# A change to a kernel

A Trainium2 kernel in raw Bass. Each change is traced through the code before it is run; then its result is given, and at the end why.

## The inputs

The reference program's inputs, by name, type and shape:

~~~text
L0_attn_x: float32 [4, 512, 128]
L0_attn_w_qkv: float32 [128, 384]
L0_attn_w_proj: float32 [128, 128]
L0_ffn_Wg: float32 [8, 128, 128]
L0_ffn_Wu: float32 [8, 128, 128]
L0_ffn_Wd: float32 [8, 128, 128]
L0_ffn_Wr: float32 [128, 8]
L0_ffn_temperature: float32 [1]
L1_attn_Wq: float32 [128, 128]
L1_attn_bq: float32 [128]
L1_attn_Wk: float32 [128, 128]
L1_attn_bk: float32 [128]
L1_attn_Wv: float32 [128, 128]
L1_attn_bv: float32 [128]
L1_attn_Wo: float32 [128, 128]
L1_attn_bo: float32 [128]
L1_ffn_router_w: float32 [32, 128]
L1_ffn_router_bias: float32 [32]
L1_ffn_gate_w: float32 [32, 128, 128]
L1_ffn_up_w: float32 [32, 128, 128]
L1_ffn_down_w: float32 [32, 128, 128]
L1_ffn_sgate_w: float32 [512, 128]
L1_ffn_sup_w: float32 [512, 128]
L1_ffn_sdown_w: float32 [128, 512]
~~~

## The kernel

This version passes the check below. Parts that the changes do not touch are left out, as marked.

~~~python
import math
from contextlib import ExitStack
import numpy as np
import concourse.bass as bass
from concourse import mybir
F32 = mybir.dt.float32
F32R = mybir.dt.float32r
U32 = mybir.dt.uint32
I32 = mybir.dt.int32
ALU = mybir.AluOpType
ACT = mybir.ActivationFunctionType
AX = mybir.AxisListType.X
P = 128
class Signal:
    def __init__(self, sem, step=1):
        self.sem, self.step, self.base = sem, step, 0
        self.inc = sem, step
    def __call__(self, n):
        return self.sem, self.base + n * self.step
    def ends(self, n):
        self.base += n * self.step
def build(nc, a, out):
    B, S, D = a["x"].shape
    T = B * S
    NT = T // P
    TB = S // P
    GW = 4 * P
    NG = T // GW
    PE, DVE, SCL, POOL, SP = nc.tensor, nc.vector, nc.scalar, nc.gpsimd, nc.sync
    with ExitStack() as ctx:
        def sb(name, shape, dt=F32, scope=ctx):
            return scope.enter_context(nc.sbuf_tensor(name, shape, dt))
# ... lines 33 to 35 left out
        bank = [banks[:, n, :] for n in range(8)]
        x = sb("x", [P, NT, D])
        ROW = D + 8
# ... lines 39 to 47 left out
        ones, before = sb("ones", [P, P]), sb("before", [P, P])
# ... lines 49 to 60 left out
        for g in range(NG):
            SP.dma_start(x[:, 4 * g:4 * g + 4, :], xr[:, 4 * g:4 * g + 4, :]).then_inc(*x_loaded[g].inc)
# ... lines 63 to 73 left out
        wq1, wk1, wv1, wo1 = (load_small(n, [D, D], a[n]) for n in ("Wq", "Wk", "Wv", "Wo"))
# ... lines 75 to 122 left out
        def DV(instruction):
            instruction.then_inc(*dve_chain.inc)
            links["dve"] += 1
            DVE.wait_ge(*dve_chain(links["dve"]))
# ... lines 127 to 130 left out
        def keep_busy(n, b):
            for _ in range(n):
                PE.matmul(b[:, 0:3 * D], ident[:, :], wqkv[:, :], start=True, stop=True)
        var_ready, rstd_ready, xn_ready = signal("var_ready"), signal("rstd_ready"), signal("xn_ready")
        xT_transposed, xT_ready = signal("xT_transposed"), signal("xT_ready")
        def ln_dve(updated):
            def statistics(g):
                ts = range(4 * g, 4 * g + 4)
                DVE.wait_ge(*updated[g])
# ... lines 140 to 145 left out
                DVE.tensor_scalar(rstd[:, 4 * g:4 * g + 4], mv[:, 4 * g:4 * g + 4, 1], 1e-5, None, ALU.add).then_inc(*var_ready.inc)
            def normalise(g):
                DVE.wait_ge(*rstd_ready(g + 1))
                if g == 0 and xT_transposed.base:
                    DVE.wait_ge(*xT_transposed(0))
                for t in range(4 * g, 4 * g + 4):
                    last = DVE.tensor_scalar(xn[:, t, :], x[:, t, :], mv[:, t, 0:1], rstd[:, t:t + 1], ALU.subtract, ALU.mult)
                last.then_inc(*xn_ready.inc)
# ... lines 154 to 160 left out
            yield NG - 1
        def ln_pool():
            for g in range(NG):
                r = rstd[:, 4 * g:4 * g + 4]
# ... lines 165 to 172 stand in the diff
                b = bank[6 + g % 2]
                PE.wait_ge(*xn_ready(g + 1))
                PE.wait_ge(*updated[g])
                if g > 1:
                    PE.wait_ge(*xT_ready(g - 1))
# ... lines 178 to 184 stand in the diff
            for g in range(NG):
                SCL.wait_ge(*xT_transposed(g + 1))
                SCL.copy(xnT[:, g * GW:(g + 1) * GW], bank[6 + g % 2][:, :]).then_inc(*xT_ready.inc)
                yield g
        def ln_ends():
            for s in (var_ready, rstd_ready, xn_ready, xT_transposed, xT_ready):
                s.ends(NG)
        x_high, x_low = sb("x_high", [P, T], F32R), sb("x_low", [P, T], F32R)
        class Expert:
            def __init__(self, name, scope=ctx):
                self.w = sb(f"w{name}", [P, 3, P], F32, scope)
                self.high, self.low = (sb(f"w_{n}{name}", [P, 2, P], F32R, scope) for n in ("high", "low"))
        kept = [Expert(f"{n}") for n in range(4)]
# ... lines 198 to 200 left out
        x_high_ready, x_low_ready = signal("x_high_ready"), signal("x_low_ready")
# ... lines 202 to 204 left out
        gate_done, up_done, down_done = signal("gate_done"), signal("up_done"), signal("down_done")
        silu_done, hidden_done, added = signal("silu_done"), signal("hidden_done"), signal("added")
        logits_done, logits_read = signal("logits_done"), signal("logits_read")
        route_exp_in, route_exp_done = signal("route_exp_in"), signal("route_exp_done")
        r = {n: sb(f"r_{n}", [P, NT, 32]) for n in ("a", "b", "c", "d")}
        top = sb("top", [P, NT, 8])
# ... lines 211 to 239 left out
        class FFN0:
            E, W = 8, Wr0
# ... lines 242 to 311 left out
        NE, TOPK, SHARED = 32, 4, 4
# ... lines 313 to 318 left out
        def clear_sorted_rows():
            for c in range(NE * T // (16 * P)):
                SP.dma_start(sorted_rows[c * 16 * P:(c + 1) * 16 * P, :].rearrange("(p r) w -> p r w", r=16),
                             zeros[:, :].unsqueeze(1).broadcast_to([P, 16, ROW])).then_inc(*zeroed.inc)
# ... lines 323 to 328 left out
        def parts_of(home):
            flat, taken = home[:, :, :].rearrange("p e c -> p (e c)").bitcast(F32), [0]
            def part(*shape):
                start = taken[0]
                taken[0] += math.prod(shape)
                piece = flat[:, start:taken[0]]
# ... lines 335 to 346 left out
        sp_register = [SP.alloc_register(f"sp_row{n}") for n in range(8)]
        z, hot, product, mask = (r[n] for n in "abcd")
        def product3(ps, expert, n, cols):
            PE.matmul(ps, expert.high[:, n, :], x_high[:, cols], start=True, stop=False)
# ... lines 351 to 361 stand in the diff
                self.spread32 = product[0:32, :, :].rearrange("p t e -> p (t e)")[:, 0:2 * P].rearrange("p (c j) -> p c j", j=P)
                self.diagonal = hot[:, :, :].rearrange("p t e -> p (t e)")[:, 0:3 * P].rearrange("p (c j) -> p c j", j=P)
                self.chosen, self.opened = own_sb("chosen", [P, NE]), own_sb("opened", [P, NE])
# ... lines 365 to 371 stand in the diff
            def scalar_split(self, g):
                cols = slice(g * GW, (g + 1) * GW)
                SCL.wait_ge(*up_done(self.first // NG * (g + 1)))
                SCL.wait_ge(*xT_ready(self.groups + g + 1))
                SCL.copy(x_high[:, cols], xnT[:, cols]).then_inc(*x_high_ready.inc)
            def scalar_exp(self, g):
                zg = z[:, 4 * g:4 * g + 4, :]
                SCL.wait_ge(*route_exp_in(self.ins + g + 1))
                SCL.activation(zg, zg, ACT.Exp).then_inc(*route_exp_done.inc)
            def pool_rstd(self, g):
                rg = rstd[:, 4 * g:4 * g + 4]
                POOL.wait_ge(*var_ready(self.groups + g + 1))
                POOL.tensor_tensor(rg, rg, mhalf[:, 4 * g:4 * g + 4], ALU.pow).then_inc(*rstd_ready.inc)
            def pool_dispatch(self, g, part):
                POOL.wait_ge(*rows_ready(g + 1))
                for t in range(4):
                    POOL.indirect_dma_start(sorted_rows, bass.IndirectOffsetOnAxis(self.row_of[:, g, 4 * part + t:4 * part + t + 1], 0),
                                            rows_x[:, 4 * g + t, :], None).then_inc(*dispatched.inc)
            def vector_group(self, g, updated):
                ts, ids = range(4 * g, 4 * g + 4), slice(4 * g, 4 * g + 4)
                DVE.wait_ge(*updated[g])
# ... lines 393 to 398 left out
                DVE.tensor_scalar(rstd[:, ids], mv[:, ids, 1], 1e-5, None, ALU.add).then_inc(*var_ready.inc)
                yield "variance"
                DVE.wait_ge(*rstd_ready(self.groups + g + 1))
                for t in ts:
                    last = DVE.tensor_scalar(xn[:, t, :], x[:, t, :], mv[:, t, 0:1], rstd[:, t:t + 1], ALU.subtract, ALU.mult)
                last.then_inc(*xn_ready.inc)
# ... lines 405 to 416 stand in the diff
                DV(DVE.tensor_reduce(out=rg, in_=zg, axis=AX, op=ALU.add))
                DV(DVE.reciprocal(rg, rg))
                DV(DVE.tensor_tensor(zg, zg, spread, ALU.mult))
                for t in ts:
                    last = DVE.max(out=top[:, t, :], in_=z[:, t, :])
                DV(last)
                for t in ts:
                    last = DVE.max_index(out=topi[:, t, :], in_max=top[:, t, :], in_values=z[:, t, :])
# ... lines 425 to 433 left out
                DVE.tensor_reduce(out=mask[:, ids, :].rearrange("p t e -> p (t e)"),
                                  in_=hot[:, :, :].rearrange("p (n t) e -> p (t e) n", n=TOPK), axis=AX, op=ALU.add).then_inc(*mask_ready.inc)
# ... lines 436 to 451 left out
            def tensor_transposes(self, g):
                PE.wait_ge(*xn_ready(self.groups + g + 1))
                PE.wait_ge(*xT_ready(self.groups + g))
                for t in range(4):
                    last = PE.transpose(bank[6][:, t * P:(t + 1) * P], xn[:, 4 * g + t, :], ident[:, :])
                last.then_inc(*xT_transposed.inc)
            def tensor_logits(self, g):
                PE.wait_ge(*xT_ready(self.groups + g + 1))
                if g:
                    PE.wait_ge(*rows_ready(g))
                for t in range(4):
                    cols = slice((4 * g + t) * P, (4 * g + t + 1) * P)
                    last = PE.matmul(bank[7][:, t * NE:(t + 1) * NE], xnT[:, cols], Wr1[:, :], start=True, stop=True)
                last.then_inc(*logits_done.inc)
            def tensor_rank(self, g):
                PE.wait_ge(*mask_ready(g + 1))
                rank = bank[7][:, P:2 * P]
                m = mask[:, 4 * g:4 * g + 4, :].rearrange("p t e -> p (t e)")
                PE.matmul(rank, before[:, :], m, start=True, stop=False, skip_group_check=True)
                if g:
                    PE.wait_ge(*rows_ready(g))
                    PE.matmul(rank, ones[:, :], self.so_far[:, g, :].unsqueeze(1).broadcast_to([P, 4, NE]),
                              start=False, stop=False, skip_group_check=True)
                for t in range(3):
                    last = PE.matmul(rank[:, (t + 1) * NE:P], ones[:, :], mask[:, 4 * g + t, :].unsqueeze(1).broadcast_to([P, 3 - t, NE]),
                                     start=False, stop=t == 2, skip_group_check=True)
                last.then_inc(*rank_mm.inc)
            def vector_tables(self):
# ... lines 480 to 508 left out
            def tensor_tables(self):
                PE.wait_ge(*rows_ready(NG))
                PE.matmul(bank[7][0:32, 0:1], self.so_far[:, NG, :], ones[:, 0:1], start=True, stop=True).then_inc(*count_mm.inc)
                PE.wait_ge(*tiles_ready(1))
                PE.matmul(bank[7][:, 0:64], self.spread32[:, 1, :], upto[:, :], start=True, stop=True)
                PE.matmul(bank[7][:, 64:96], self.spread32[:, 0, :], ident[0:32, 0:32], start=True, stop=True).then_inc(*upto_mm.inc)
                PE.wait_ge(*spread_ready(1))
                PE.matmul(bank[7][:, 0:3 * P], ones[:, :], self.diagonal[:, :, :].rearrange("p c j -> p (c j)"),
                          start=True, stop=True).then_inc(*spread_mm.inc)
            def scalar_shared(self, s):
                SCL.wait_ge(*gate_done(s + 1))
                if s > 1:
                    SCL.wait_ge(*hidden_done(s - 1))
                SCL.activation(sg[s % 2][:, :], bank[s % 2][:, :], ACT.Silu).then_inc(*silu_done.inc)
            def vector_shared(self, s):
                DVE.wait_ge(*silu_done(s + 1))
                DVE.wait_ge(*up_done(s + 1))
                if s > 1:
                    DVE.wait_ge(*down_done(s - 1))
                DVE.tensor_tensor(hT[s % 2][:, :], sg[s % 2][:, :], bank[2 + s % 2][:, :], ALU.mult).then_inc(*hidden_done.inc)
            def vector_shared_add(self, g):
                xg = x[:, 4 * g:4 * g + 4, :]
                DVE.wait_ge(*down_done(self.first + 4 * g + 4))
                DVE.scalar_tensor_tensor(out=xg, in0=bank[4 + g % 2][:, :].rearrange("p (j d) -> p j d", d=D), scalar=0.5,
                                         in1=xg, op0=ALU.mult, op1=ALU.add).then_inc(*shared_added.inc)
            def vector_weights(self):
                w, total = wtab[:, :, 0:TOPK], red["b"][:, :]
                DV(DVE.tensor_reduce(out=total, in_=top[:, :, 0:TOPK], axis=AX, op=ALU.add))
                DV(DVE.tensor_scalar(total, total, 1e-12, None, ALU.max))
                DV(DVE.reciprocal(total, total))
                DV(DVE.tensor_scalar(total, total, 0.5, None, ALU.mult))
                DV(DVE.tensor_tensor(w, top[:, :, 0:TOPK], bcast(total, TOPK), ALU.mult))
            def tensor_gate_up(self, s, experts, loads):
# ... lines 542 to 545 left out
                if g == 0:
                    PE.wait_ge(*w_low_ready(loads + e + 1))
# ... lines 548 to 553 left out
            def tensor_down(self, s, experts):
                g, e = divmod(s - self.first, SHARED)
                PE.wait_ge(*hidden_done(s + 1))
                if e == 0 and g > 1:
                    PE.wait_ge(*shared_added(g - 1))
                elif e == 0 and self.first:
                    PE.wait_ge(*scaled_done(self.first - 1 + g))
                for j in range(4):
                    last = PE.matmul(bank[4 + g % 2][:, j * P:(j + 1) * P], hT[s % 2][:, j * P:(j + 1) * P], experts[e].w[:, 2, :],
# ... lines 563 to 569 stand in the diff
                h = [own_sb(f"h{p}", [P, GW]) for p in range(2)]
                y = [own_sb(f"y{p}", [P, GW]) for p in range(3)]
                back = [own_sb("back", [P, TOPK, GW]), xnT[:, :].rearrange("p (n c) -> p n c", n=TOPK)]
                def tiles_of_quad(q):
                    return min(4, TILES - 4 * q)
                def pairs(q):
                    b = 2 + 2 * (q % 2)
# ... lines 577 to 582 stand in the diff
                            SP.wait_ge(*tT_mm(q - 2))
                            SP.wait_ge(*goal_ready(q - 2))
                        if q % 2 == 0:
                            SP.load(sp_register, table[0:1, 1, 4 * q:4 * q + 8])
                        for i in range(4):
                            row = SP.snap(sp_register[4 * (q % 2) + i], min_val=0, max_val=NE * T - P)
                            SP.dma_start(tile[q % 3][:, i, :], sorted_rows[bass.ds(row, P), :]).then_inc(*tile_loaded[q % 3].inc)
                    for p in range(3):
                        SP.wait_ge(*returned[p](sum(tiles_of_quad(q) for q in range(p, QUADS, 3))))
                    for g in range(NG):
                        if g > 1:
                            SP.wait_ge(*combined(g - 1))
# ... lines 595 to 598 left out
                def pool_engine():
                    for q in range(QUADS):
                        POOL.wait_ge(*goal_ready(q + 1))
                        POOL.wait_ge(*rows_out_ready(q + 1))
                        for i in range(tiles_of_quad(q)):
                            POOL.indirect_dma_start(expert_rows, bass.IndirectOffsetOnAxis(goal[:, 4 * q + i:4 * q + i + 1], 0),
                                                    y[q % 3][:, i * P:(i + 1) * P], None).then_inc(*returned[q % 3].inc)
                def scalar_engine():
# ... lines 607 to 611 left out
                    def silu(q):
                        SCL.wait_ge(*pair_mm(q + 1))
                        SCL.wait_ge(*hidden_done(self.steps))
# ... lines 615 to 617 left out
                    def evict_hT(q):
                        SCL.wait_ge(*hrT_mm(q + 1))
                        SCL.wait_ge(*down_done(self.steps))
# ... lines 621 to 630 left out
                def vector_engine():
# ... lines 632 to 636 left out
                    def goals(q):
                        rows, js = tile[q % 3], slice(4 * q, 4 * q + 4)
# ... lines 639 to 642 left out
                        DVE.tensor_tensor(goal[:, js], part[:, :], self.spare_at[:, js], ALU.add).then_inc(*goal_ready.inc)
# ... lines 644 to 671 left out
                def tensor_engine():
# ... lines 673 to 684 left out
                    def gate_up_rows(q):
# ... lines 686 to 692 left out
                        for i in range(4):
                            ps, rows = pairs(q)[:, i, :], slice(i * P, (i + 1) * P)
# ... lines 695 to 729 left out
                done = [combined(g + 1) for g in range(NG)]
                for s in (mask_ready, rank_mm, rows_ready, shared_added, combined, sorted_low_ready):
                    s.ends(NG)
                for s in (count_mm, tiles_ready, upto_mm, spread_ready, spread_mm, table_ready):
                    s.ends(1)
                dispatched.ends(4 * TOPK * NG)
                for s in (tT_mm, t_high_ready, t_low_ready, goal_ready, pair_mm, silu_ready, hr_ready, hrT_mm, hrT_ready, rows_mm, rows_out_ready):
                    s.ends(QUADS)
                for p in range(3):
                    tile_loaded[p].ends(4 * len(range(p, QUADS, 3)))
                    returned[p].ends(sum(tiles_of_quad(q) for q in range(p, QUADS, 3)))
# ... lines 741 to 749 stand in the diff
                s.ends(loads)
            for n in range(2):
                expert_loaded[n].ends(len(range(4 * n, min(loads, 4 * n + 4))))
            route_exp_in.ends(ins)
            route_exp_done.ends(outs)
        def load_experts(experts, source, n):
            for e, expert in enumerate(experts):
                SP.dma_start(expert.w[:, :, :], source[e:e + 1, :, :, :].rearrange("o p k n -> p (o k) n")).then_inc(*expert_loaded[n].inc)
        def high_part(expert, i):
            SCL.wait_ge(*expert_loaded[i // 4](4))
            SCL.copy(expert.high[:, :, :], expert.w[:, 0:2, :]).then_inc(*w_high_ready.inc)
        def low_part(expert, i):
            POOL.wait_ge(*w_high_ready(i + 1))
            POOL.tensor_tensor(expert.low[:, :, :], expert.w[:, 0:2, :], expert.high[:, :, :], ALU.subtract).then_inc(*w_low_ready.inc)
        def ffn0(updated, outer, srt=None):
            first = not x_high_ready.base
            inner = outer.enter_context(ExitStack())
# ... lines 767 to 771 left out
            rows, STEPS = FFN0.E, NG * FFN0.E
            steps = STEPS + (4 * SHARED if srt else 0)
            fresh_loads = len(fresh)
            VECTOR = {0: ("variance",), 1: ("normalised",), 5: ("scores",), 7: ("top",), 8: ("hot",), 9: ("counted",), 11: ("rows",)}
            TRANSPOSES, LOGITS, RANK = 2, 4, 9
            COPY, SPLIT, EXP = 3, 4, 6
            def groups_at(s, after):
                g, rest = divmod(s - after, rows)
                return [g - 1] if srt and rest == 0 and 0 < g <= NG else []
            def sync_engine():
                if not first:
                    SP.wait_ge(*updated[-1])
                load_experts(fresh[0:4], a["ffn0_w"][known:known + 4, :, :, :], 0)
                load_experts(fresh[4:8], a["ffn0_w"][4:8, :, :, :] if first else a["ffn1_w"][0:4, :, :, :], 1)
                if srt:
                    for c in range(8):
                        SP.dma_start(routed.down[:, 4 * c:4 * c + 4, :], a["ffn1_w"][4 + 4 * c:8 + 4 * c, :, 2, :]
                                     .rearrange("e k n -> k e n")).then_inc(*routed.down_loaded.inc)
            def pool_engine():
                for g in ln_pool():
                    pass
                def low(g):
                    cols = slice(g * GW, (g + 1) * GW)
                    POOL.wait_ge(*x_high_ready(g + 1))
# ... lines 796 to 819 left out
            def scalar_engine():
                def split(g):
                    cols = slice(g * GW, (g + 1) * GW)
                    SCL.wait_ge(*xT_ready(g + 1))
                    SCL.copy(x_high[:, cols], xnT[:, cols]).then_inc(*x_high_ready.inc)
# ... lines 825 to 832 left out
                def scale(s):
# ... lines 834 to 836 left out
                    SCL.wait_ge(*down_done(s + 1))
# ... lines 838 to 868 left out
            def vector_engine():
# ... lines 870 to 874 left out
                DVE.wait_ge(*logits_done(NG))
                FFN0.read_logits(bank[3][:, 0:NT * rows].rearrange("p (t e) -> p t e", e=rows))
                route = FFN0.route()
                def hidden(s):
                    DVE.wait_ge(*silu_done(s + 1))
                    DVE.wait_ge(*up_done(s + 1))
                    if s > 1:
                        DVE.wait_ge(*down_done(s - 1))
                    DVE.tensor_tensor(hT[s % 2][:, :], sg[s % 2][:, :], bank[2 + s % 2][:, :], ALU.mult).then_inc(*hidden_done.inc)
                def add(s):
# ... lines 885 to 889 left out
                    DVE.tensor_tensor(xg, ys[s % 2][:, :].rearrange("p (j d) -> p j d", d=D), xg, ALU.add).then_inc(*added.inc)
                pieces = [srt.vector_group(g, [added(rows * (n + 1)) for n in range(NG)]) for g in range(NG)] if srt else []
# ... lines 892 to 917 left out
            def tensor_engine():
                def logits(g):
                    PE.wait_ge(*xT_ready(g + 1))
                    PE.wait_ge(*updated[-1])
# ... lines 922 to 924 left out
                    last.then_inc(*logits_done.inc)
# ... lines 926 to 942 left out
                def down(s):
# ... lines 944 to 951 left out
                    last.then_inc(*down_done.inc)
# ... lines 953 to 969 left out
            sync_engine()
            pool_engine()
            scalar_engine()
            vector_engine()
# ... lines 974 to 1062 stand in the diff
        R = S // M
        HALF = [slice(0, 64), slice(64, P)]
        res_done = signal("res_done")
        q_mm, k_mm, v_mm = signal("q_mm"), signal("k_mm"), signal("v_mm")
        q_ready, k_ready, v_ready = signal("q_ready"), signal("k_ready"), signal("v_ready")
        def attn0(updated, scope):
            def own(name, shape):
                return sb(name, shape, F32, scope)
# ... lines 1071 to 1120 left out
            NI = B * NK
# ... lines 1122 to 1137 left out
            def pool_engine():
# ... lines 1139 to 1161 left out
            def sync_engine():
                SP.wait_ge(*W_ready(B))
                SP.wait_ge(*KB_ready(B))
                for c in range(8):
                    if c > 1:
                        SP.wait_ge(*routed.high_ready(c - 1))
                    SP.dma_start(routed.low[:, 4 * c:4 * c + 4, :].bitcast(F32),
                                 a["ffn1_w"][4 + 4 * c:8 + 4 * c, :, 0:2, :].rearrange("e k c n -> k e (c n)")).then_inc(*routed.loaded[c % 2].inc)
            def scalar_engine():
                for g in ln_scalar():
                    pass
                SCL.wait_ge(*updated[-1])
                SCL.wait_ge(*attn0_const(1))
                for b in range(B):
                    cols = slice(b * S, (b + 1) * S)
                    SCL.wait_ge(*q_mm(b + 1))
                    SCL.mul(qT[:, cols], bank[3 * (b % 2)][:, :], HD ** -0.5).then_inc(*q_ready.inc)
# ... lines 1179 to 1249 left out
            def vector_engine():
# ... lines 1251 to 1381 left out
            def tensor_engine():
# ... lines 1383 to 1404 left out
                def scores3(i):
                    b, k, rows = item(i)
# ... lines 1407 to 1445 left out
                def values3(q):
                    PE.wait_ge(*e3t_ready(4 * q + 2))
                    PE.wait_ge(*e3t_ready(4 * q + 3))
                    for j in range(TB):
                        for i in range(4 * q, 4 * q + 4):
                            b, k, rows = item(i)
# ... lines 1452 to 1473 left out
                def times(b, X, cols, done):
# ... lines 1475 to 1479 left out
                    last.then_inc(*done.inc)
# ... lines 1481 to 1527 left out
                def output(t):
                    PE.wait_ge(*svT_ready(t + 1))
                    if t:
                        PE.wait_ge(*res_done(t))
                    PE.matmul(bank[7][:, 0:D], svT[t % 2][:, :], wproj[:, :], start=True, stop=True).then_inc(*pr_mm.inc)
# ... lines 1533 to 1543 left out
            sync_engine()
            pool_engine()
            scalar_engine()
            vector_engine()
            tensor_engine()
            done = [res_done(TB * (b + 1)) for b in range(B)]
            ln_ends()
            for signal_of_b in (q_mm, k_mm, v_mm, q_ready, k_ready, v_ready):
# ... lines 1552 to 1560 stand in the diff
            mw, sw = own("mw", [P, B * NW]), own("sw", [P, B * NW])
            bqs = own("bqs", [P, 1])
            oT = [own(f"oT{p}", [P, S]) for p in range(2)]
            ORDER = [w for w in range(0, NW, 2)] + [w for w in range(1, NW, 2)]
            SC = 1.0 / math.sqrt(8.0)
            NI = B * NW
            vw = own("vw", [P, B, (NW + 1) * D])
            qT, kT = own("qT1", [P, T]), own("kT1", [P, T])
# ... lines 1569 to 1588 stand in the diff
                        SCL.wait_ge(*ewT_mm(i - 2))
                    SCL.activation(Ew[i % 3][:, :], bank[i % 2][:, 0:P], ACT.Exp, bias=mw[:, i:i + 1],
                                   accum_out=sw[:, i:i + 1]).then_inc(*ew_ready.inc)
                def evict(i):
# ... lines 1593 to 1596 left out
                def averages(i):
                    b, n = divmod(i, NW)
                    if n != NW - 1:
                        return
                    bo, o = bank[4 + b % 2], oT[b % 2]
                    SCL.wait_ge(*ov_mm(i + 1))
                    if b > 1:
                        SCL.wait_ge(*res_done(b - 1))
# ... lines 1605 to 1629 stand in the diff
                def normalise(i):
                    e = Ew[i % 3]
                    DVE.wait_ge(*ew_ready(i + 1))
                    DV(DVE.reciprocal(sw[:, i:i + 1], sw[:, i:i + 1]))
                    DVE.tensor_scalar(e[:, :], e[:, :], sw[:, i:i + 1], None, ALU.mult).then_inc(*ew_scaled.inc)
                def residual(i):
                    b, n = divmod(i, NW)
                    if n != NW - 1:
# ... lines 1638 to 1658 stand in the diff
                        PE.wait_ge(*q_ready(b))
                        PE.wait_ge(*k_ready(b))
                    PE.matmul(bank[0][:, :], wq1[:, :], xnT[:, cols], start=True, stop=True).then_inc(*q_mm.inc)
                    PE.matmul(bank[1][:, :], wk1[:, :], xnT[:, cols], start=True, stop=True).then_inc(*k_mm.inc)
                    for g, n in ((0, 4), (1, NW - 4)):
                        bk = bank[2 + 2 * (b % 2) + g]
                        if b > 1:
                            PE.wait_ge(*v_ready(2 * b - 2))
                        for w in range(n):
# ... lines 1668 to 1673 stand in the diff
                    b, n = divmod(i, NW)
                    win = slice(b * S + ORDER[n] * 64, b * S + ORDER[n] * 64 + P)
                    if i > 1:
                        PE.wait_ge(*ew_ready(i - 1))
# ... lines 1678 to 1683 left out
                def values(i):
                    b, n = divmod(i, NW)
                    w = ORDER[n]
                    bo = bank[4 + b % 2]
# ... lines 1688 to 1690 left out
                    PE.matmul(bo[:, w * 64:w * 64 + P], vw[:, b, w * D:(w + 1) * D], EwT[i % 2][:, :],
                              start=(n == 0), stop=(n == NW - 1), skip_group_check=True).then_inc(*ov_mm.inc)
                def output(i):
# ... lines 1694 to 1723 stand in the diff
        clear_sorted_rows()
        with ExitStack() as scope:
            updated = attn0(updated, scope)
# ... lines 1727 to 1735 stand in the diff
        SP.wait_ge(*stored(1))
_X = "x wqkv wproj Wr temp WrT rbias Wq Wk Wv Wo bq bk bv bo ffn0_w ffn1_w".split()
def kernel(**inputs):
# ... lines 1739 to 1742 left out
    i = {k: _np.asarray(v) for k, v in inputs.items()}
    t = lambda w: w.transpose(0, 2, 1)
    rows = lambda w: w.reshape(4, P, w.shape[1])
# ... lines 1746 to 1767 left out
~~~

## The check

Each version is built for the chip and then run in the instruction-level simulator with its race detector on. The run must end, and the outputs must be finite and agree with the reference within bounds. A version can fail by a data race, a semaphore race, a deadlock, NaN or inf, wrong values, a read of memory that it has not written, or a refusal by the build. The simulator fills memory that was never written with NaN and refuses most reads of bytes that still belong to an earlier tile.

## Change 1, to the kernel above

~~~diff
--- before.py
+++ after.py
@@ -165,8 +165,8 @@
                 POOL.wait_ge(*var_ready(g + 1))
                 POOL.tensor_tensor(r, r, mhalf[:, 4 * g:4 * g + 4], ALU.pow).then_inc(*rstd_ready.inc)
                 yield g
-        def ln_tensor(updated, warm):
-            if warm:
+        def ln_tensor(updated, warm, together=True):
+            if warm and together:
                 PE.wait_ge(*updated[-1])
                 keep_busy(5, bank[5])
             for g in range(NG):
@@ -178,7 +178,7 @@
                 for t in range(4):
                     last = PE.transpose(b[:, t * P:(t + 1) * P], xn[:, 4 * g + t, :], ident[:, :])
                 last.then_inc(*xT_transposed.inc)
-                if g < NG - 1 and warm:
+                if g < NG - 1 and warm and together:
                     keep_busy(2, bank[5])
                 yield g
         def ln_scalar():
@@ -351,11 +351,11 @@
             PE.matmul(ps, expert.high[:, n, :], x_low[:, cols], start=False, stop=False)
             return PE.matmul(ps, expert.low[:, n, :], x_high[:, cols], start=False, stop=True)
         class Sorted:
-            def __init__(self, name, scope, groups, steps, ins, outs):
+            def __init__(self, name, scope, splits, steps, ins, outs):
                 def own_sb(n, shape, dt=F32):
                     return sb(f"{n}_{name}", shape, dt, scope)
                 self.own_sb, self.scope = own_sb, scope
-                self.groups, self.first, self.steps, self.ins, self.outs = groups, steps, steps + 4 * SHARED, ins, outs
+                self.groups, self.splits, self.first, self.steps, self.ins, self.outs = NG, splits, steps, steps + 4 * SHARED, ins, outs
                 self.expert_of, self.so_far = own_sb("expert_of", [P, NG, TOPK, 4]), own_sb("so_far", [P, NG + 1, NE])
                 self.place, self.row_of = own_sb("place", [P, 4 * TOPK]), own_sb("row_of", [P, NG, 4 * TOPK], U32)
                 self.column, self.tiles_of = own_sb("column", [32, 2]), own_sb("tiles_of", [32, 16])
@@ -365,7 +365,6 @@
                 self.found, self.facts = own_sb("found", [P, 3, NE]), own_sb("facts", [P, 4])
                 self.table = own_sb("table", [1, 2, P], I32)
                 self.expert_at, self.spare_at, self.valid = (own_sb(n, [P, P]) for n in ("expert_at", "spare_at", "valid"))
-                self.tile = [own_sb(f"tile{p}", [P, 4, ROW]) for p in range(3)]
             def scalar_transposed(self, g):
                 SCL.wait_ge(*xT_transposed(self.groups + g + 1))
                 SCL.copy(xnT[:, g * GW:(g + 1) * GW], bank[6][:, :]).then_inc(*xT_ready.inc)
@@ -405,12 +404,12 @@
                 yield "normalised"
                 cols, zg, rg = slice(g * GW, (g + 1) * GW), z[:, ids, :], red["a"][:, ids]
                 spread = rg.unsqueeze(2).broadcast_to([P, 4, NE])
-                DVE.wait_ge(*logits_done(self.groups + g + 1))
+                DVE.wait_ge(*logits_done(self.splits + g + 1))
                 DV(DVE.tensor_tensor(zg, bank[7][:, 0:P].rearrange("p (t e) -> p t e", e=NE),
                                      rbias[:, :].unsqueeze(1).broadcast_to([P, 4, NE]), ALU.add))
                 DV(DVE.tensor_reduce(out=rg, in_=zg, axis=AX, op=ALU.max))
                 DVE.tensor_tensor(zg, zg, spread, ALU.subtract).then_inc(*route_exp_in.inc)
-                DVE.wait_ge(*x_high_ready(self.groups + g + 1))
+                DVE.wait_ge(*x_high_ready(self.splits + g + 1))
                 DVE.tensor_tensor(x_low[:, cols], xnT[:, cols], x_high[:, cols], ALU.subtract).then_inc(*sorted_low_ready.inc)
                 yield "scores"
                 DVE.wait_ge(*route_exp_done(self.outs + g + 1))
@@ -563,7 +562,8 @@
                                      start=e == j == 0, stop=e == j == SHARED - 1, skip_group_check=True)
                 last.then_inc(*down_done.inc)
             def tiles(self):
-                own_sb, tile, table = self.own_sb, self.tile, self.table
+                own_sb, table = self.own_sb, self.table
+                tile = [own_sb(f"tile{p}", [P, 4, ROW]) for p in range(3)]
                 goal = own_sb("goal", [P, 4 * QUADS], U32)
                 match, part = own_sb("match", [P, 4, TOPK]), own_sb("part", [P, 4])
                 t_high, t_low = ([own_sb(f"t_{n}{p}", [P, GW], F32R) for p in range(2)] for n in ("high", "low"))
@@ -577,6 +577,7 @@
                     return banks[:, b:b + 2, :].rearrange("p b (i c) -> p (b i) c", c=2 * P)
                 def sync_engine():
                     SP.wait_ge(*table_ready(1))
+                    SP.wait_ge(*down_done(self.steps))
                     SP.wait_ge(*dispatched(4 * TOPK * NG))
                     for q in range(QUADS):
                         if q > 2:
@@ -741,9 +742,11 @@
                 for p in range(2):
                     back_loaded[p].ends(TOPK * NG // 2)
                 return done
-        def stage_ends(groups, steps, loads, ins, outs):
-            for s in (var_ready, rstd_ready, xn_ready, xT_transposed, xT_ready, x_high_ready, logits_done):
+        def stage_ends(groups, splits, steps, loads, ins, outs):
+            for s in (var_ready, rstd_ready, xn_ready, xT_transposed, xT_ready):
                 s.ends(groups)
+            for s in (x_high_ready, logits_done):
+                s.ends(splits)
             for s in (gate_done, up_done, down_done, silu_done, hidden_done):
                 s.ends(steps)
             for s in (w_high_ready, w_low_ready):
@@ -974,89 +977,12 @@
             tensor_engine()
             inner.close()
             done = srt.tiles() if srt else [added(rows * (g + 1)) for g in range(NG)]
-            stage_ends(2 * NG if srt else NG, steps, fresh_loads, 1 + (NG if srt else 0), 2 + (NG if srt else 0))
+            stage_ends(2 * NG if srt else NG, 2 * NG if srt else NG, steps, fresh_loads, 1 + (NG if srt else 0), 2 + (NG if srt else 0))
             x_low_ready.ends(NG)
             logits_read.ends(1)
             wtab_ready.ends(1)
             scaled_done.ends(STEPS)
             added.ends(STEPS)
-            return done
-        def ffn1(updated, srt):
-            steps = 4 * SHARED
-            SCORES_AT, RANK_AFTER, TABLES_AFTER = {0: 1, 3: 2, 6: 3}, {1: 1, 4: 2, 7: 3}, 9
-            def sync_engine():
-                SP.wait_ge(*down_done(0))
-                load_experts(kept, a["ffn1_w"][0:4, :, :, :], 0)
-            def pool_engine():
-                for g in range(NG):
-                    srt.pool_rstd(g)
-                for i in range(SHARED):
-                    low_part(kept[i], i)
-                for g in range(NG):
-                    for part in range(4):
-                        srt.pool_dispatch(g, part)
-            def scalar_engine():
-                for g in range(NG):
-                    srt.scalar_transposed(g)
-                    high_part(kept[g], g)
-                    srt.scalar_split(g)
-                srt.scalar_exp(0)
-                for s in range(steps):
-                    srt.scalar_shared(s)
-                    if s in SCORES_AT:
-                        srt.scalar_exp(SCORES_AT[s])
-            def vector_engine():
-                pieces = [srt.vector_group(g, updated) for g in range(NG)]
-                def until(g, name):
-                    while next(pieces[g]) != name:
-                        pass
-                for n in range(NG + 1):
-                    if n < NG:
-                        until(n, "variance")
-                    if n > 0:
-                        until(n - 1, "normalised")
-                until(0, "rows")
-                for s in range(steps):
-                    srt.vector_shared(s)
-                    g, e = divmod(s, SHARED)
-                    if g and e == 0:
-                        srt.vector_shared_add(g - 1)
-                    if s in SCORES_AT:
-                        until(SCORES_AT[s], "scores")
-                    if s in RANK_AFTER:
-                        until(RANK_AFTER[s], "rows")
-                    if s == TABLES_AFTER:
-                        srt.vector_tables()
-                srt.vector_weights()
-                srt.vector_shared_add(NG - 1)
-            def tensor_engine():
-                PE.wait_ge(*updated[-1])
-                keep_busy(5, bank[5])
-                for g in range(NG):
-                    srt.tensor_transposes(g)
-                    if g == 0:
-                        srt.tensor_logits(0)
-                    if g < NG - 1:
-                        keep_busy(2, bank[5])
-                srt.tensor_rank(0)
-                srt.tensor_gate_up(0, kept, 0)
-                for s in range(steps):
-                    if s + 1 < steps:
-                        srt.tensor_gate_up(s + 1, kept, 0)
-                    if s in SCORES_AT:
-                        srt.tensor_logits(SCORES_AT[s])
-                    srt.tensor_down(s, kept)
-                    if s in RANK_AFTER:
-                        srt.tensor_rank(RANK_AFTER[s])
-                    if s == TABLES_AFTER:
-                        srt.tensor_tables()
-            sync_engine()
-            pool_engine()
-            scalar_engine()
-            vector_engine()
-            tensor_engine()
-            done = srt.tiles()
-            stage_ends(NG, steps, SHARED, NG, NG)
             return done
         H, HD, M = 16, 8, 64
         NK = H // 2
@@ -1552,9 +1478,10 @@
                 signal_of_b.ends(B)
             res_done.ends(NT)
             return done
-        def attn1(updated, scope):
+        def attn1(updated, outer, srt):
+            inner = outer.enter_context(ExitStack())
             def own(name, shape):
-                return sb(name, shape, F32, scope)
+                return sb(name, shape, F32, inner)
             NW = 2 * S // P - 1
             Ew = [own(f"Ew{p}", [P, P]) for p in range(3)]
             EwT = [own(f"EwT{p}", [P, P]) for p in range(2)]
@@ -1569,20 +1496,42 @@
             bqs_ready = signal("bqs_ready")
             sc_mm, mw_ready, ew_ready, ew_scaled = (signal(n) for n in ("sc_mm", "mw_ready", "ew_ready", "ew_scaled"))
             ewT_mm, ewT_ready, ov_mm, oT_ready, po_mm = (signal(n) for n in ("ewT_mm", "ewT_ready", "ov_mm", "oT_ready", "po_mm"))
+            ROUNDS, steps = NI + 4, 4 * SHARED
+            done = [res_done(b + 1) for b in range(B)]
+            VECTOR = {0: ("variance",), 1: ("normalised",), 5: ("scores",), 6: ("top",), 7: ("hot",), 8: ("counted",), 10: ("rows",)}
+            TRANSPOSES, LOGITS, RANK = 2, 4, 9
+            COPY, SPLIT, EXP = 2, 3, 5
+            def batch_at(n, after):
+                b, rest = divmod(n - after - 3, NW)
+                return [b - 1] if rest == 0 and 0 < b <= B else []
+            def sync_engine():
+                SP.wait_ge(*down_done(0))
+                load_experts(kept, a["ffn1_w"][0:4, :, :, :], 0)
             def pool_engine():
                 for g in ln_pool():
                     pass
+                for i in range(SHARED):
+                    low_part(kept[i], i)
+                srt.pool_rstd(0)
+                for b in range(B):
+                    for part in range(4):
+                        srt.pool_dispatch(b, part)
+                        if part == 0 and b + 1 < B:
+                            srt.pool_rstd(b + 1)
             def scalar_engine():
-                for g in ln_scalar():
-                    pass
-                SCL.wait_ge(*updated[-1])
-                SCL.wait_ge(*bqs_ready(1))
-                for b in range(B):
+                def evict_qk(b):
                     cols = slice(b * S, (b + 1) * S)
                     SCL.wait_ge(*q_mm(b + 1))
                     SCL.activation(qT[:, cols], bank[0][:, :], ACT.Identity, bias=bqs[:, 0:1], scale=SC).then_inc(*q_ready.inc)
                     SCL.wait_ge(*k_mm(b + 1))
                     SCL.activation(kT[:, cols], bank[1][:, :], ACT.Identity, bias=bk1[:, 0:1]).then_inc(*k_ready.inc)
+                SCL.wait_ge(*bqs_ready(1))
+                for g in ln_scalar():
+                    if g > 0:
+                        evict_qk(g - 1)
+                evict_qk(B - 1)
+                for i in range(SHARED):
+                    high_part(kept[i], i)
                 def exp(i):
                     SCL.wait_ge(*mw_ready(i + 1))
                     if i > 2:
@@ -1605,25 +1554,34 @@
                     SCL.copy(o[:, 0:64], bo[:, 0:64])
                     SCL.mul(o[:, 64:S - 64], bo[:, 64:S - 64], 0.5)
                     SCL.copy(o[:, S - 64:S], bo[:, S - 64:S]).then_inc(*oT_ready.inc)
-                for n in range(NI + 3):
+                for n in range(ROUNDS + steps):
                     if n < NI:
                         exp(n)
                     if 1 < n <= NI + 1:
                         evict(n - 2)
-                    if n > 2:
+                    if 2 < n <= NI + 2:
                         averages(n - 3)
+                    if n >= ROUNDS:
+                        srt.scalar_shared(n - ROUNDS)
+                    for b in batch_at(n, COPY):
+                        srt.scalar_transposed(b)
+                    for b in batch_at(n, SPLIT):
+                        srt.scalar_split(b)
+                    for b in batch_at(n, EXP):
+                        srt.scalar_exp(b)
             def vector_engine():
-                for g in ln_dve(updated):
-                    pass
-                DVE.wait_ge(*updated[-1])
                 DVE.wait_ge(*smalls)
                 DVE.tensor_scalar(bqs[:, :], bq1[:, :], SC, None, ALU.mult).then_inc(*bqs_ready.inc)
-                for b in range(B):
+                def add_bias(b):
                     for g, n in ((0, 4), (1, NW - 4)):
                         DVE.wait_ge(*v_mm(2 * b + g + 1))
                         DVE.tensor_tensor(vw[:, b, 4 * g * D:(4 * g + n) * D].rearrange("p (w d) -> p w d", d=D),
                                           bank[2 + 2 * (b % 2) + g][:, 0:n * P].rearrange("p (w d) -> p w d", d=D),
                                           bv1[:, :].unsqueeze(1).broadcast_to([P, n, D]), ALU.add).then_inc(*v_ready.inc)
+                for g in ln_dve(updated):
+                    if g > 0:
+                        add_bias(g - 1)
+                add_bias(B - 1)
                 def maximum(i):
                     DVE.wait_ge(*sc_mm(i + 1))
                     DVE.tensor_reduce(out=mw[:, i:i + 1], in_=bank[i % 2][:, 0:P], axis=AX, op=ALU.max, negate=True).then_inc(*mw_ready.inc)
@@ -1638,21 +1596,31 @@
                         return
                     xs = x[:, b * TB:(b + 1) * TB, :]
                     DVE.wait_ge(*po_mm(b + 1))
-                    DV(DVE.tensor_tensor(xs, bank[6 + b % 2][:, :].rearrange("p (j d) -> p j d", d=D), xs, ALU.add))
+                    DV(DVE.tensor_tensor(xs, bank[6][:, :].rearrange("p (j d) -> p j d", d=D), xs, ALU.add))
                     DVE.tensor_tensor(xs, xs, bo1[:, :].unsqueeze(1).broadcast_to([P, TB, D]), ALU.add).then_inc(*res_done.inc)
-                for n in range(NI + 4):
+                pieces = [srt.vector_group(b, done) for b in range(B)]
+                for n in range(ROUNDS + steps):
                     if n < NI:
                         maximum(n)
                     if 0 < n <= NI:
                         normalise(n - 1)
-                    if n > 3:
+                    if 3 < n < ROUNDS:
                         residual(n - 4)
+                    if n >= ROUNDS:
+                        srt.vector_shared(n - ROUNDS)
+                        g, e = divmod(n - ROUNDS, SHARED)
+                        if g and e == 0:
+                            srt.vector_shared_add(g - 1)
+                    for after, names in VECTOR.items():
+                        for b in batch_at(n, after):
+                            for piece in names:
+                                assert next(pieces[b]) == piece
+                srt.vector_tables()
+                srt.vector_weights()
+                srt.vector_shared_add(NG - 1)
             def tensor_engine():
-                for g in ln_tensor(updated, True):
-                    pass
-                PE.wait_ge(*updated[-1])
                 PE.wait_ge(*smalls)
-                for b in range(B):
+                def project(b):
                     cols = slice(b * S, (b + 1) * S)
                     PE.wait_ge(*xT_ready(b + 1))
                     if b:
@@ -1668,6 +1636,10 @@
                             c = b * S + (4 * g + w) * 64
                             last = PE.matmul(bk[:, w * P:(w + 1) * P], xnT[:, c:c + P], wv1[:, :], start=True, stop=True)
                         last.then_inc(*v_mm.inc)
+                for g in ln_tensor(updated, True, together=False):
+                    if g > 0:
+                        project(g - 1)
+                project(B - 1)
                 PE.wait_ge(*v_ready(2 * B))
                 PE.wait_ge(*k_ready(B))
                 def scores(i):
@@ -1694,30 +1666,48 @@
                     b, n = divmod(i, NW)
                     if n != NW - 1:
                         return
-                    bo = bank[6 + b % 2]
                     PE.wait_ge(*oT_ready(b + 1))
-                    if b > 1:
-                        PE.wait_ge(*res_done(b - 1))
+                    if b:
+                        PE.wait_ge(*xT_ready(NG + b))
                     for j in range(TB):
-                        last = PE.matmul(bo[:, j * P:(j + 1) * P], oT[b % 2][:, j * P:(j + 1) * P], wo1[:, :], start=True, stop=True)
+                        last = PE.matmul(bank[6][:, j * P:(j + 1) * P], oT[b % 2][:, j * P:(j + 1) * P], wo1[:, :], start=True, stop=True)
                     last.then_inc(*po_mm.inc)
-                for n in range(NI + 4):
+                for n in range(ROUNDS + steps):
                     if n < NI:
                         scores(n)
                     if 1 < n <= NI + 1:
                         transposed(n - 2)
                     if 2 < n <= NI + 2:
                         values(n - 3)
-                    if n > 3:
+                    if 3 < n < ROUNDS:
                         output(n - 4)
+                    s = n - ROUNDS
+                    if s == -1:
+                        srt.tensor_gate_up(0, kept, 0)
+                    if 0 <= s < steps - 1:
+                        srt.tensor_gate_up(s + 1, kept, 0)
+                    for b in batch_at(n, TRANSPOSES):
+                        srt.tensor_transposes(b)
+                    for b in batch_at(n, LOGITS):
+                        srt.tensor_logits(b)
+                    for b in batch_at(n, RANK):
+                        srt.tensor_rank(b)
+                    if s >= 0:
+                        srt.tensor_down(s, kept)
+                srt.tensor_tables()
+            sync_engine()
             pool_engine()
             scalar_engine()
             vector_engine()
             tensor_engine()
-            done = [res_done(b + 1) for b in range(B)]
-            ln_ends()
-            res_done.ends(B)
-            return done
+            inner.close()
+            finished = srt.tiles()
+            stage_ends(2 * NG, NG, steps, SHARED, NG, NG)
+            for signal_of_b in (q_mm, k_mm, q_ready, k_ready, res_done):
+                signal_of_b.ends(B)
+            for signal_of_half in (v_mm, v_ready):
+                signal_of_half.ends(2 * B)
+            return finished
         constants()
         with ExitStack() as scope:
             updated = ffn0([s(1) for s in x_loaded], scope)
@@ -1727,9 +1717,7 @@
         with ExitStack() as scope:
             updated = ffn0(updated, scope, Sorted("0", scope, NG, 32, 1, 2))
         with ExitStack() as scope:
-            updated = attn1(updated, scope)
-        with ExitStack() as scope:
-            updated = ffn1(updated, Sorted("1", scope, 0, 0, 0, 0))
+            updated = attn1(updated, scope, Sorted("1", scope, 0, 0, 0, 0))
         stored = signal("stored", 16)
         SP.wait_ge(*updated[-1])
         SP.dma_start(out.rearrange("b (t p) d -> p (b t) d", p=P), x[:, :, :]).then_inc(*stored.inc)
~~~

### Trace

1. Hunks in order.
 - `ln_tensor`: new flag `together`, which gates the bank 5 `keep_busy` calls.
 - `Sorted`: `groups` is now always NG. New `splits` indexes `logits_done` and `x_high_ready`.
 - `tile` buffers move into `tiles()`, and SP gains `down_done(self.steps)`.
 - `stage_ends` gains `splits`, and the ffn0 call is adapted.
 - `ffn1` is deleted.
 - `attn1` takes `outer, srt`. Its own buffers go in `inner`.
 - `attn1` adds round tables, kept-weight loads on SP, a new Pool order, LN/projection interleaving, output projection in bank 6, and the shared experts in rounds from ROUNDS on.
 - The stage calls at the end merge.

2. Sizes. `bank[0][:, :]` receives `cols` of width S, and one group GW = 512 fills a bank, so S = 512, TB = 4 and B = NG. The deleted `SCORES_AT` reaches group 3, so NG = B = 4. NW = 2·512/128 − 1 = 7, NI = 28, ROUNDS = 32, steps = 16, giving 48 rounds.

3. `together=False` drops the fillers in bank 5 and the `PE.wait_ge(*updated[-1])` ahead of them. Projection of odd b writes v into bank 5. The removed `PE.wait_ge(*updated[-1])` is replaced per group by `PE.wait_ge(*updated[g])` in the loop, and project(3) runs after group 3.

4. Counts. ffn0 passes `splits` NG and had `groups` NG, so its values are unchanged. In attn1 the LN gives 4 `xT_ready`, and the sorted part waits for `self.groups + g + 1` = 5..8. `stage_ends(2 * NG, NG, ...)` adds 8 to those and 4 to `x_high_ready` and `logits_done`. These agree.

5. Does moving `tile` expose freed `inner` memory? SP now waits `down_done(self.steps)`. The last down waits for `hidden_done`, which DVE issues after all its attention rounds. PE matmuls complete in program order, so all reads of `oT`, `vw` and `qT` are finished. Closed by the new wait.

6. Bank 6. LN transposes of group 2 in bank 6 are read before `xT_ready(3)`, and project(3) waits for 4. Output of batch b ≥ 1 waits `xT_ready(NG + b)`, the copy of batch b − 1. Transposes of b wait `xn_ready(NG + b + 1)`, issued by DVE after the residual read bank 6 and raised `res_done(b + 1)`. Closed for every b.

7. xnT reuse. `scalar_transposed(0)` waits `xT_transposed(5)`, incremented by a PE transpose issued after all four `project` calls. In-order matmul completion covers the v reads.

8. Kept experts. SP waits `down_done(0)`, SCL `high_part` waits the load, Pool `low_part` waits `w_high_ready`. All of these come after the previous stage's readers.

9. Round tables. `batch_at(n, after)` yields batch β when n = 10 + 7β + after.
 - DVE, β = 0: variance 10, normalised 11, scores 15, top 16, hot 17, counted 18, rows 20.
 - DVE, β = 1: variance 17, normalised 18, scores 22, rows 27.
 - PE: transposes 12, logits 14, rank 19 for β = 0.
 - SCL: copy 12, split 13, exp 15.
 The pieces of two batches overlap: normalised(1) stands in round 18, rows(0) in round 20.

10. Pool order: `srt.pool_rstd(0)`, then for b = 0 `srt.pool_dispatch(0, 0)`, and only then `if part == 0 and b + 1 < B: srt.pool_rstd(b + 1)`. The dispatch starts with `POOL.wait_ge(*rows_ready(g + 1))`, so `rstd_ready` number NG + 2 is not issued until `rows_ready(1)` holds.

11. Does DVE need that rstd first? In round 18, `batch_at(18, 1)` is divmod(14, 7) = (2, 0), so batch 1. `vector_group(1)` executes `DVE.wait_ge(*rstd_ready(self.groups + g + 1))`, which is `rstd_ready(6)`. LN gave 4 and `pool_rstd(0)` the fifth. The sixth stands behind Pool's wait for `rows_ready(1)`.

12. Who raises `rows_ready(1)`? The increment is in left-out lines of `vector_group`. It follows the mask reduction that raises `mask_ready` and, for `row_of`, must follow the rank. PE's `tensor_rank(0)` is in round 19 and the piece named "rows" in round 20. Could it come as early as round 17? PE's round 19 first runs `transposed(17)`, which takes Ew scaled by DVE's `normalise(17)` in round 18, so a rank result cannot reach DVE in round 17. Could it be the "counted" piece of round 18? The loop over `VECTOR.items()` visits key 1 before key 8, so normalised(1) still precedes it on the DVE queue. No permitted placement frees it.

13. The cycle: DVE in round 18 waits for rstd_ready(6). Pool's `pool_rstd(1)` stands behind `pool_dispatch(0, 0)`, waiting for rows_ready(1). That increment is later on DVE's own queue. Pool and DVE run their queues in order, so neither passes its wait. The old `ffn1` issued all `pool_rstd(g)` before any dispatch, and this order is lost.

14. Remaining places. Gate bank 0 at s = 0 follows scores(26). PE's values(27) needs a later SCL eviction, so exp(26) has been issued and, SCL being FIFO, finished. `tensor_tables` follows the loop on PE, and `vector_tables` follows it on DVE with matching waits. The space total cannot be formed from the printed lines. Some waits in `tensor_gate_up` are left out.

15. Weighing. Banks, counts and buffer reuse close where printed. The DVE–Pool cycle of step 13 is independent of timing and is met in round 18 of the merged attention stage, before any output. The exact place of the `rows_ready` increment is unseen, and every place consistent with the rank dependence leaves the cycle. The forecast is a deadlock.

Verdict before the run: it deadlocks (chance of passing: 6 in 100).

### Result

The version deadlocked.

~~~text
DeadlockException: Deadlock detected!
simulate(): machine quiescent with 11 timeline(s) still parked — deadlock:
  Core 0: DVE waits for PL, PL waits for DVE.
  Core 0: DVE is stuck at I-12000 (TensorScalarPtr, kernel.py:402): rstd_ready (Sem110) is 21 and must be >= 22. PL I-11247 (TensorTensor, kernel.py:383) would add 1, but comes 8 instructions after I-11235, where PL is stuck; 2 more instructions would add to it.
  Core 0: PL is stuck at I-11235 (RegisterMove, just before kernel.py:387): rows_ready (Sem141) is 4 and must be >= 5. DVE I-12025 (TensorScalarPtr, kernel.py:448) would add 1, but comes 15 instructions after I-12000, where DVE is stuck; 3 more instructions would add to it.
  Core 0: SP is stuck at I-12958 (EventSemaphore, just before kernel.py:587): table_ready (Sem148) is 1 and must be >= 2. DVE I-12341 (TensorScalarPtr, kernel.py:506) would add 1, but comes 203 instructions after I-12000, where DVE is stuck.
  Core 0: PE is stuck at I-12583 (EventSemaphore, just before kernel.py:455): xn_ready (Sem111) i
~~~

## Trying a fix

Steps 10 to 13 found this. With bases 16 and 4 from the earlier stages, DVE's `rstd_ready` 21 against 22 is `rstd_ready(6)`, and PL's `rows_ready` 4 against 5 is `rows_ready(1)`. A repair must put `pool_rstd(b + 1)` before dispatch b.

~~~diff
--- before.py
+++ after.py
@@ -1515,8 +1515,8 @@
                 srt.pool_rstd(0)
                 for b in range(B):
+                    if b + 1 < B:
+                        srt.pool_rstd(b + 1)
                     for part in range(4):
                         srt.pool_dispatch(b, part)
-                        if part == 0 and b + 1 < B:
-                            srt.pool_rstd(b + 1)
             def scalar_engine():
                 def evict_qk(b):
~~~

`variance` of batch b + 1 stands in DVE round 17 + 7b, `normalised` in 18 + 7b and `rows` of b in 20 + 7b. Pool now meets its waits in that order, so no cycle remains. The counts and the space total stay the same. The remaining risk is a fault after round 18 that the deadlock hid, in the shared experts' rounds or the tables; the printed waits there close, so passing is likely. Chance of passing: 86 in 100.

The patched version passed the check.

The run confirms that the cycle is gone and that no later fault shows in this check; the patched version was not run on a chip. The patch cures the fault, giving up only the slot of `pool_rstd(b + 1)` between two dispatch parts. "A repair must put" holds while the rounds stay as printed and Pool computes the rstd. A schedule in which DVE normalises batch b + 1 only after the rows of batch b would also break the cycle, but the transposes and the copy would have to move with it; such a schedule was not tried.

## Why change 1 failed

The deciding rule is that a wait blocks everything later on its queue, so work that another engine needs early may not stand behind a wait for that engine's later result. The rule comes from the message and from the Trainium skill's PSUM page, which calls the VectorE and GpSimd queues strict FIFO. A chip would hang too: the skill's page on hangs names unsatisfiable semaphore waits as a cause. Before the change, `ffn1` had every rstd issued ahead of the first dispatch.

The trace in hindsight. The forecast was right, and steps 10 to 13 decided it. Step 12 placed the `rows_ready` increment without its left-out line; the message puts it 15 instructions after I-12000 on DVE. The step could also have noted that in round 19 PE issues `tensor_transposes(1)` before `tensor_rank(0)`. PE is in fact parked on `xn_ready`, so the rank needed for `rows_ready(1)` is itself behind batch 1's normalisation. The doubts in step 14, the space total and the unseen waits of `tensor_gate_up`, are settled for this check by the patched version, which leaves both as they were.

To carry over. When a stage is interleaved in rounds, write each engine's order for two neighbouring batches and check that nothing batch b + 1 needs early is queued behind a wait for a result of batch b that itself comes only after that need on the needing engine's queue. Here that was `pool_rstd(b + 1)` behind the `rows_ready` wait of `pool_dispatch(b, 0)`.
